# A change to a kernel

A Trainium2 kernel in raw Bass. Each change is traced through the code before it is run; then its result is given, and at the end why.

## The inputs

From the reference program:

~~~python
kernel_name = 'mk_flamingo_gated_d1_seqx_r4_a47b34'
~~~

The reference program's inputs, by name, type and shape:

~~~text
x: float32 [8, 100, 256]
ctx_1024: float32 [8, 361, 256]
g_xattn: float32 [1]
g_ffn: float32 [1]
L0_xattn_wq_w: float32 [256, 256]
L0_xattn_wk_w: float32 [256, 256]
L0_xattn_wv_w: float32 [256, 256]
L0_xattn_dense_w: float32 [256, 256]
L0_xattn_wq_b: float32 [256]
L0_xattn_wk_b: float32 [256]
L0_xattn_wv_b: float32 [256]
L0_xattn_dense_b: float32 [256]
L0_ffn_w1: float32 [1024, 256]
L0_ffn_b1: float32 [1024]
L0_ffn_w2: float32 [256, 1024]
L0_ffn_b2: float32 [256]
~~~

## The kernel

This version passes the check below. Parts that the changes do not touch are left out, as marked.

~~~python
from contextlib import ExitStack
import numpy as np
import concourse.bass as bass
from concourse import mybir
F32 = mybir.dt.float32
BF16 = mybir.dt.bfloat16
I32 = mybir.dt.int32
ALU = mybir.AluOpType
ACT = mybir.ActivationFunctionType
AX_X = mybir.AxisListType.X
NB, LQ, D = 8, 100, 256
LK, NH, DH = 361, 16, 16
F = 1024
P = 128
CH = D // P
FCH = F // P
KEYS = [121, 120, 120]
KOFF = [0, 121, 241]
NC = len(KEYS)
G = 4
UNITS = (NH // G) * NC
KQ = LK + LQ
EPS = 1e-5
SCALE = DH ** -0.5
TWO_ONES = float(np.array([0x3F803F80], np.uint32).view(np.float32)[0])
ROUND = 1.5 * 2.0 ** 23
QMAX = 127.0
TERMS = [(0, 0), (0, 1), (0, 2), (1, 0), (1, 1), (2, 0)]
NT = len(TERMS)
TR = NT * DH
# ... lines 31 to 36 stand in the diff
    ctx = ExitStack()
    with ctx:
        def sb(name, shape, dt=F32):
            return ctx.enter_context(nc.sbuf_tensor(name, shape, dt))
        def pb(name, shape, dt=F32):
            return ctx.enter_context(nc.psum_tensor(name, shape, dt))
        def sem(name):
            return ctx.enter_context(nc.semaphore(name))
        def pair(name):
            return [sem(f"{name}{n}") for n in range(2)]
# ... lines 47 to 53 stand in the diff
        w1_sb = sb("w1_sb", [P, CH, F])
        w2_sb = sb("w2_sb", [P, FCH, D])
# ... lines 56 to 67 stand in the diff
        ident = sb("ident", [P, P])
        identb = sb("identb", [P, P], BF16)
        ones = sb("ones", [P, P])
        bst = sb("bst", [LQ, NB, 6])
        mv = sb("mv", [LQ, NB, 2])
        ve = sb("ve", [LQ, NB])
        rstd = sb("rstd", [LQ, NB])
        nt = sb("nt", [LQ, 3, NB])
        xn = sb("xn", [LQ, D])
        xnT = sb("xnT", [P, CH, LQ])
        kqf = sb("kqf", [P, CH * KQ])
        res = sb("res", [P, CH * KQ])
        parts = sb("parts", [P, 3, CH * KQ], BF16)
        stk_k_flat = sb("stk_k", [TR + MR, RING * NH * LK], BF16)
        stk_k = stk_k_flat[:, :].rearrange("r (o h k) -> r o h k", o=RING, h=NH)
        stk_q = sb("stk_q", [TR + MR, RING, NH, LQ], BF16)
# ... lines 84 to 89 stand in the diff
        rden = sb("rden", [LQ, NH])
        cn = sb("cn", [LQ, D])
        cnT = sb("cnT", [P, CH, LQ])
        wsum = sb("wsum", [P, 2])
        wmean = sb("wmean", [P, 2])
        wscale = sb("wscale", [P, 2])
        wdeq = sb("wdeq", [P, 2])
        wjunk = sb("wjunk", [P, CH * F])
        wt = sb("wt", [P, 2, CH * F])
# ... lines 99 to 112 left out
        q1T = sb("q1T", [P, CH, LQ], BF16)
# ... lines 114 to 118 left out
        q2T = sb("q2T", [P, FCH, LQ], BF16)
        xb2 = sb("xb2", [LQ, 2, D])
        yo = sb("yo", [LQ, 2, D])
        ps_t = pb("ps_t", [P, 2, 512])
# ... lines 123 to 137 stand in the diff
        tanh_done = sem("tanh_done")
# ... lines 139 to 145 stand in the diff
        dve = sem("dve")
        pool = sem("pool")
        xn_ready = sem("xn_ready")
        p0_done = sem("p0_done")
        r1_done = sem("r1_done")
# ... lines 151 to 159 stand in the diff
        pv_done = sem("pv_done")
        raw_done = sem("raw_done")
        full = pair("full")
        free = pair("free")
# ... lines 164 to 171 left out
        y_ready = sem("y_ready")
        K0_AT, XT_AT, K1_AT, Q_AT = 3, 3, 4, 4
# ... lines 174 to 179 stand in the diff
            def __init__(self, n, base):
                self.n, self.base = n, base
                self.kqv = n + 2 < NB
                self.maxs = -1 <= n < NB - 1
                self.attn = 0 <= n < NB
                self.up = 0 <= n - 1 < NB
# ... lines 186 to 193 stand in the diff
            def bank(self, name):
                return (self.base + self.names.index(name)) % 2
            def before(self, name):
                return (self.base + self.names.index(name)) // 2
            def step_before(self):
                return (self.base - 1) % 2, (self.base - 1) // 2 + 1
        STEPS, at = [], 0
# ... lines 201 to 206 left out
        def take(eng, st, name):
            wait(eng, free[st.bank(name)], st.before(name))
            return ps_m[st.bank(name)]
        def given(eng, st, name):
            eng.wait_ge(full[st.bank(name)], st.before(name) + 1)
            return ps_m[st.bank(name)]
        def rows_of(part, of):
            return [t for t, term in enumerate(TERMS) if term[of] == part]
        def wait_stacks(eng, b):
            eng.wait_ge(stacked[b % RING], STACKS * (b // RING + 1))
        block = ctx.enter_context(nc.Block())
        @block.sync
# ... lines 219 to 232 stand in the diff
                    sp.wait_ge(t_full, UNITS * (b - RING + 1))
                for t in rows_of(part, 0):
                    sp.dma_start(stk_k[t:TR:NT, b % RING].rearrange("d h k -> d (h k)"), parts[:, part, 0:CH * LK]
                                 ).then_inc(stacked[b % RING], 16)
                for t in rows_of(part, 1):
                    sp.dma_start(stk_q[t:TR:NT, b % RING].rearrange("d h k -> d (h k)"), parts[:, part, CH * LK:CH * KQ]
                                 ).then_inc(stacked[b % RING], 16)
            def maxima(b, st):
                sp.wait_ge(free[st.bank("mT")], st.before("mT") + 1)
# ... lines 242 to 259 stand in the diff
                    sp.dma_start(out[b - 2], yo[:, b % 2]).then_inc(out_done[b % 2], 16)
            for st in STEPS:
# ... lines 262 to 265 left out
        def _(gp):
            n = [0]
            def link(ins):
# ... lines 269 to 280 stand in the diff
            gp.wait_ge(consts, 2)
            def residue(b, part):
                if part == 1:
                    gp.wait_ge(p0_done, b + 1)
                    nc.gpsimd.tensor_tensor(res[:, :], kqf[:, :], parts[:, 0], ALU.subtract).then_inc(r1_done, 1)
# ... lines 286 to 301 stand in the diff
            def up(b):
                gp.wait_ge(factors, b + 1)
                link(nc.gpsimd.tensor_scalar(xq[:, :], xc[:, :], fq[:, 0:1], ROUND, ALU.mult, ALU.add))
                nc.gpsimd.tensor_scalar(q1[:, :], xq[:, :], 1.0, -ROUND, ALU.mult, ALU.add).then_inc(q1_ready, 1)
            def down(b):
                gp.wait_ge(hq_ready, b + 1)
# ... lines 308 to 330 stand in the diff
        def _(act):
            act.sem_inc(exp_done, 2)
            act.sem_inc(raw_done, 1)
            def k_evict(b, st, c):
                ps = given(act, st, f"K{c}")
                if c == 0:
                    wait(act, r1_done, b)
                nc.scalar.activation(kqf[:, c * LK:(c + 1) * LK], ps[:, 0:LK], ACT.Identity,
                                     bias=col_sb[:, 0, c:c + 1]).then_inc(free[st.bank(f"K{c}")], 1)
            def q_evict(b, st):
                ps = given(act, st, "Q")
                nc.scalar.activation(kqf[:, CH * LK:CH * LK + LQ], ps[:, 0:LQ], ACT.Identity, bias=col_sb[:, 1, 0:1])
                nc.scalar.activation(kqf[:, CH * LK + LQ:CH * KQ], ps[:, LQ:2 * LQ], ACT.Identity,
                                     bias=col_sb[:, 1, 1:2]).then_inc(free[st.bank("Q")], 1)
            def xT_evict(b, st):
                ps = given(act, st, "xT")
                nc.scalar.activation(xnT[:, :, :], ps[:, 0:CH * LQ].rearrange("p (c q) -> p c q", c=CH),
                                     ACT.Copy).then_inc(free[st.bank("xT")], 1)
            def part0(b, st):
                act.wait_ge(free[st.bank("Q")], st.before("Q") + 1)
                act.wait_ge(free[st.bank("K1")], st.before("K1") + 1)
                before = b - 1
                if b != 0:
                    wait_stacks(act, before)
                nc.scalar.activation(parts[:, 0], kqf[:, :], ACT.Copy).then_inc(p0_done, 1)
            def part1(b):
                act.wait_ge(r1_done, b + 1)
                nc.scalar.activation(parts[:, 1], res[:, :], ACT.Copy).then_inc(p1_done, 1)
            def exps(b, u):
                c = u % NC
                act.wait_ge(t_full, UNITS * b + u + 1)
# ... lines 362 to 368 stand in the diff
                ps = given(act, st, "q1T").bitcast(BF16)
                nc.scalar.activation(q1T[:, :, :], ps[:, 0:CH * LQ].rearrange("p (c q) -> p c q", c=CH),
                                     ACT.Copy).then_inc(free[st.bank("q1T")], 1)
# ... lines 372 to 378 left out
            def to_steps(b):
                act.wait_ge(factors, b + 2)
                nc.scalar.activation(hq[:, :], hg[:, :], ACT.Copy, scale=fq[:, 1:2], bias=ROUND).then_inc(hq_ready, 1)
            def q2T_evict(st):
# ... lines 383 to 394 stand in the diff
                        xT_evict(b + 2, st)
                    if st.kqv and u == Q_AT:
# ... lines 397 to 407 left out
                if st.attn:
                    act.wait_ge(pv_done, 3 + UNITS * (b + 1))
                    nc.scalar.activation(raw[:, :, :], ps_o[:, 0:NH // G * LQ].rearrange("p (g q) -> p g q", q=LQ),
                                         ACT.Copy).then_inc(raw_done, 1)
                if st.up:
                    gelu(b - 1, st)
# ... lines 414 to 427 stand in the diff
        @block.vector
        def _(dv):
            n = [0]
            def link(ins, between=None):
                n[0] += 1
                ins.then_inc(dve, 1)
                if between:
                    between()
                dv.wait_ge(dve, n[0])
            V = nc.vector
            def rsqrt(y, v, t0, t1, between=None):
                link(V.tensor_scalar(y.bitcast(I32), v.bitcast(I32), -0.5, float(0x5F3759DF), ALU.mult, ALU.add), between)
                for _ in range(3):
# ... lines 441 to 455 stand in the diff
                V.tensor_scalar(xn[:, :], x_sb[:, b, :],
                                mv[:, b, 0:1], rstd[:, b:b + 1], ALU.subtract, ALU.mult).then_inc(xn_ready, 1)
            def maxes(b, lo, hi):
                for s in range(lo, hi):
                    dv.wait_ge(s_full, NH * b + s + 1)
                    V.reduce_max(mx[:, s:s + 1], ps_s[0:LQ, s % 3, 0:LK], AX_X).then_inc(s_read, 1)
            def minus_max(b):
                dv.wait_ge(s_read, NH * (b + 1))
# ... lines 464 to 478 stand in the diff
                    last = V.tensor_tensor(
                        va[0:KEYS[c], b % 2, c, :, 0:DH],
                        ps[0:KEYS[c], (c % 2) * D:(c % 2) * D + D].rearrange("k (h d) -> k h d", d=DH),
                        bv[0:KEYS[c], :].rearrange("k (h d) -> k h d", d=DH), ALU.add)
                last.then_inc(free[st.bank(name)], 1)
            def normalize(b, st):
                ps = given(dv, st, "rawT")[0:LQ, :].rearrange("q (s e) -> q s e", e=32)
                link(V.reciprocal(rden[:, :], ps[:, :, DH]))
                V.tensor_tensor(cn[:, :].rearrange("q (s d) -> q s d", d=DH), ps[:, :, 0:DH],
# ... lines 488 to 495 stand in the diff
                n[0] += 1
                V.bn_stats(bstf[:, :], x1[:, b % 2]).then_inc(dve, 1)
# ... lines 498 to 513 left out
            def scales(up, down, between):
# ... lines 515 to 519 left out
                V.scalar_tensor_tensor(out=dq[:, o], in0=am[:, o], scalar=1e-5 / QMAX, in1=wdeq[0:LQ, o],
                                       op0=ALU.max, op1=ALU.mult)
                V.scalar_tensor_tensor(out=fq[:, o], in0=inv[:, o], scalar=QMAX * 1e5, in1=rs[:, o],
# ... lines 523 to 528 stand in the diff
            def result(b, st):
                ps = given(dv, st, "y")
                if b >= 2:
                    dv.wait_ge(out_done[b % 2], 16 * (b // 2))
                V.scalar_tensor_tensor(out=yo[:, b % 2], in0=ps[0:LQ, 0:D], scalar=dq[:, 1:2], in1=xb2[:, b % 2],
# ... lines 534 to 541 stand in the diff
                    place[0] += 1
                    if st.up and at_ == 0:
# ... lines 544 to 547 left out
                    elif st.up and at_ == 2:
                        V.reduce_max(big[:, 0:1], xc[:, :], AX_X, apply_absolute_value=True)
                    elif 0 <= at_ - QUIET < early:
# ... lines 551 to 571 stand in the diff
                for job, after in (("h0", HEADS_BY[H0_AT + 1]), ("h1", HEADS_BY[H1_AT + 1]), ("", NH)):
                    if st.maxs:
                        maxes(b + 1, done, after)
# ... lines 575 to 580 stand in the diff
                    values(b + 1, st, "V01")
                if st.attn:
# ... lines 583 to 592 left out
                    result(b - 2, st)
                if st.attn:
# ... lines 595 to 607 stand in the diff
        def _(pe):
            MM = nc.tensor.matmul
            pe.sem_inc(pv_done, 3)
            def xT(b, st):
                ps = take(pe, st, "xT")
                pe.wait_ge(xn_ready, b + 1)
                for c in range(CH):
                    last = nc.tensor.transpose(ps[:, c * LQ:(c + 1) * LQ], xn[:, c * P:(c + 1) * P], ident[0:LQ, 0:LQ])
                last.then_inc(full[st.bank("xT")], 1)
# ... lines 617 to 622 stand in the diff
                              start=(c == 0), stop=(c == CH - 1))
# ... lines 624 to 629 stand in the diff
                        last = MM(ps[:, half * LQ:(half + 1) * LQ], w_sb[:, 0, c, half * P:(half + 1) * P],
                                  xnT[:, c, :], start=(c == 0), stop=(c == CH - 1))
                last.then_inc(full[st.bank("Q")], 1)
# ... lines 633 to 638 stand in the diff
                              w_sb[:, 2, c, :], start=(c == 0), stop=(c == CH - 1))
                if k != 0:
                    last.then_inc(full[st.bank(name)], 1)
            def scores_q(b, lo, hi):
                for s in range(lo, hi):
                    if s == 0:
                        wait_stacks(pe, b)
# ... lines 646 to 651 stand in the diff
                nc.tensor.transpose(ps.bitcast(BF16)[0:MR * NH, 0:LQ], nm[:, :, :].rearrange("q m s -> q (m s)"),
# ... lines 653 to 659 stand in the diff
                    s = g * G + j
                    last = MM(ps_t[0:KEYS[c], u % 2, j * LQ:(j + 1) * LQ],
# ... lines 662 to 664 left out
            def mix(b, u, st):
                g, c = u // NC, u % NC
                if u == 0:
# ... lines 668 to 675 stand in the diff
                              pr[0:KEYS[c], u % 3, j * LQ:(j + 1) * LQ], start=(c == 0), stop=(c == NC - 1))
                last.then_inc(pv_done, 1)
# ... lines 678 to 683 left out
            def cnT_(b, st):
                ps = take(pe, st, "cnT")
                pe.wait_ge(free[st.bank("rawT")], st.before("rawT") + 1)
                for c in range(CH):
                    last = nc.tensor.transpose(ps[:, c * LQ:(c + 1) * LQ], cn[:, c * P:(c + 1) * P], ident[0:LQ, 0:LQ])
# ... lines 689 to 694 stand in the diff
                last.then_inc(full[st.bank("dense")], 1)
            def up_T(b, st):
# ... lines 697 to 700 left out
                last.then_inc(full[st.bank("q1T")], 1)
            def up_mm(b, st, half):
                ps = take(pe, st, f"h{half}")
# ... lines 704 to 710 stand in the diff
                last.then_inc(full[st.bank(f"h{half}")], 1)
            def down_T(b, st):
                ps = take(pe, st, "q2T").bitcast(BF16)
                pe.wait_ge(q2_ready, b + 1)
                for c in range(FCH):
                    last = nc.tensor.transpose(ps[:, c * LQ:(c + 1) * LQ], q2[:, c * P:(c + 1) * P], identb[0:LQ, 0:LQ])
# ... lines 717 to 738 stand in the diff
                        mix(b, u - 1, st)
                    if st.up and u == st.place(Q1T_AT):
# ... lines 741 to 750 left out
                if st.attn:
# ... lines 752 to 759 stand in the diff
                    rawT(b, st)
# ... lines 761 to 764 left out
                if st.down:
# ... lines 766 to 779 stand in the diff
def kernel(x, ctx_1024, g_xattn, g_ffn, L0_xattn_wq_w, L0_xattn_wk_w, L0_xattn_wv_w, L0_xattn_dense_w,
# ... lines 781 to 786 left out
    sd = np.array([head_of(s) * DH + d for s in range(NH) for d in range(DH)])
    def columns(w):
        return w.T.reshape(w.shape[1] // P, P, w.shape[0]).transpose(1, 0, 2)
    arrays = {
        "x": a["x"],
        "ctxT": a["ctx_1024"].transpose(0, 2, 1).reshape(NB, CH, P, LK).transpose(0, 2, 1, 3),
        "wT": np.stack([columns(a["L0_xattn_wq_w"][kq]), columns(a["L0_xattn_wk_w"][kq]),
                        columns(a["L0_xattn_wv_w"][sd]), columns(a["L0_xattn_dense_w"][:, sd])], axis=1),
# ... lines 795 to 802 stand in the diff
    ins = [nc.dram_tensor(k, arrays[k].shape, mybir.dt.from_np(arrays[k].dtype), kind="ExternalInput").ap() for k in IN]
# ... lines 804 to 807 left out
~~~

## The check

Each version is built for the chip and then run in the instruction-level simulator with its race detector on. The run must end, and the outputs must be finite and agree with the reference within bounds. A version can fail by a data race, a semaphore race, a deadlock, NaN or inf, wrong values, a read of memory that it has not written, or a refusal by the build. The simulator fills memory that was never written with NaN and refuses most reads of bytes that still belong to an earlier tile. The race detector takes semaphore waits and drains, with what follows from them, as order. Queue order serves between TensorE's matmuls and transposes, except in the row-tile case below; on another engine it does not order a compute instruction's write after an earlier compute instruction's read, whatever the distance. It also counts as data races, when nothing orders them, two engines on one PSUM bank and 32-partition quadrant, reads included; two matmuls from different row tiles of one tiling mode into one bank and quadrant; and two Pool instructions in which different Q7 cores both read or both write the same 16 partitions, the cores being counted from each operand's start partition. A wait on an engine's compute instruction covers its earlier compute instructions. Most reads of SBUF or PSUM bytes last written under another tensor's name are refused, padding included.

## Change 1, to the kernel above

~~~diff
--- before.py
+++ after.py
@@ -31,6 +31,9 @@
 MR = 2
 RING = 3
 STACKS = 16 * 2 * NT
+HALF = NH // 2
+R1 = 3 * D + 2
+WARM = 9
 def head_of(s):
     return (s % 2) * (NH // 2) + s // 2
 def build(nc, x, ctxT, wT, w1T, w2T, cols, rows, out):
@@ -47,7 +50,7 @@
         def ring(name):
             return [sem(f"{name}{n}") for n in range(RING)]
         x_sb = sb("x_sb", [LQ, NB, D])
-        xb = sb("xb", [LQ, NB, D])
+        xb = sb("xb", [LQ, 2, D])
         x1 = sb("x1", [LQ, 2, D])
         ctx_sb = sb("ctx_sb", [P, RING, CH, LK])
         w_sb = sb("w_sb", [P, 4, CH, D])
@@ -56,12 +59,12 @@
         w1q = sb("w1q", [P, CH, F], BF16)
         w2q = sb("w2q", [P, FCH, D], BF16)
         col_sb = sb("col_sb", [P, 2, CH])
-        row_sb = sb("row_sb", [P, 3 * D + F + 2])
+        row_sb = sb("row_sb", [P, R1 + F])
         bv = row_sb[:, 0:D]
         bd = row_sb[:, D:2 * D]
         b2 = row_sb[:, 2 * D:3 * D]
-        b1 = row_sb[:, 3 * D:3 * D + F]
-        gates = row_sb[:, 3 * D + F:3 * D + F + 2]
+        gates = row_sb[:, 3 * D:R1]
+        b1 = row_sb[:, R1:R1 + F]
         tg = sb("tg", [P, 2])
         bdg = sb("bdg", [P, D])
         b2g = sb("b2g", [P, D])
@@ -84,6 +87,8 @@
         mx = sb("mx", [LQ, NH])
         nm = sb("nm", [LQ, MR, NH], BF16)
         nmT = sb("nmT", [MR * NH, LQ], BF16)
+        nmh = sb("nmh", [LQ, 2, MR, HALF], BF16)
+        nmhT = sb("nmhT", [MR * HALF, 2, LQ], BF16)
         va = sb("va", [KEYS[0], 2, NC, NH, 32])
         pr = sb("pr", [KEYS[0], 3, G * LQ])
         raw = sb("raw", [P, NH // G, LQ])
@@ -123,15 +128,16 @@
         ps_s = pb("ps_s", [P, 3, 512])
         ps_o = pb("ps_o", [P, 512])
         ps_m = [pb(f"ps_m{n}", [P, 512]) for n in range(2)]
-        s_x = sem("s_x")
-        s_wqk = sem("s_wqk")
-        s_wvd = sem("s_wvd")
+        s_x = [sem(f"s_x{n}") for n in range(3)]
+        s_wq, s_wk, s_wv, s_wd = sem("s_wq"), sem("s_wk"), sem("s_wv"), sem("s_wd")
         s_col = sem("s_col")
         s_row = sem("s_row")
+        s_b1 = sem("s_b1")
         s_w1 = sem("s_w1")
         s_w2 = sem("s_w2")
         ctx_loaded = ring("ctx_loaded")
         out_done = pair("out_done")
+        ones_made = sem("ones_made")
         ident_made = sem("ident_made")
         consts = sem("consts")
         x_stats = sem("x_stats")
@@ -139,7 +145,6 @@
         bias_gated = sem("bias_gated")
         xb_done = sem("xb_done")
         w_abs = sem("w_abs")
-        w_sum = sem("w_sum")
         w_scaled = sem("w_scaled")
         w_ternary = sem("w_ternary")
         w_bounded = sem("w_bounded")
@@ -151,9 +156,15 @@
         p1_done = sem("p1_done")
         p2_done = sem("p2_done")
         stacked = ring("stacked")
+        k0_part = sem("k0_part")
+        k0_res = sem("k0_res")
+        k0_part1 = sem("k0_part1")
+        k0_part2 = sem("k0_part2")
+        first_max = sem("first_max")
         s_full = sem("s_full")
         s_read = sem("s_read")
         nm_ready = sem("nm_ready")
+        nm0_ready = sem("nm0_ready")
         max_loaded = ring("max_loaded")
         t_full = sem("t_full")
         exp_done = sem("exp_done")
@@ -174,6 +185,7 @@
         P0_AT, STEPS_AT, P1_AT = 5, 5, 8
         Q1T_AT, H0_AT, H1_AT, Q2T_AT, V0_AT, V1_AT = 6, 7, 8, 10, 11, 11
         LATER = 2
+        WABS0_AT, WS0_AT, WABS1_AT, WS1_AT = 8, 10, 1, 4
         HEADS_BY = [0, 0, 0, 1, 3, 3, 5, 7, 10, 10, 10, 13, 16]
         EARLY, QUIET = 3, 3
         class Step:
@@ -186,8 +198,9 @@
                 self.down = 0 <= n - 2 < NB
                 kqv, up, down, maxs, attn = self.kqv, self.up, self.down, self.maxs, self.attn
                 self.names = [name for name, there in [
-                    ("K0", kqv), ("K1", kqv and not attn), ("xT", kqv), ("K1", kqv and attn), ("Q", kqv),
-                    ("q1T", up), ("h0", up), ("h1", up), ("q2T", down), ("mT", maxs), ("V01", maxs),
+                    ("K0", kqv), ("K1", kqv and n == -1), ("xT", kqv), ("K1", kqv and n != -1), ("Q", kqv),
+                    ("ws1", n == 1), ("q1T", up), ("h0", up), ("h1", up), ("q2T", down), ("V01", n == -1),
+                    ("mT0", n == -1), ("ws0", n == 0), ("mT", maxs), ("V01", maxs and n != -1),
                     ("rawT", attn), ("V2", maxs), ("cnT", attn), ("y", down), ("dense", attn)] if there]
             def place(self, unit):
                 return unit if self.maxs else min(unit + LATER, UNITS - 1)
@@ -219,14 +232,30 @@
         def _(sp):
             def load_ctx(b):
                 sp.dma_start(ctx_sb[:, b % RING], ctxT[b]).then_inc(ctx_loaded[b % RING], 16)
-            sp.dma_start(w_sb[:, 1], wT[:, 1]).then_inc(s_wqk, 16)
+            sp.dma_start(x_sb[:, 0], x[0]).then_inc(s_x[0], 16)
+            sp.dma_start(w_sb[:, 1], wT[:, 1]).then_inc(s_wk, 16)
             load_ctx(0)
-            sp.dma_start(x_sb[:, :, :], x.rearrange("b q d -> q b d")).then_inc(s_x, 16)
-            sp.dma_start(col_sb[:, :, :], cols).then_inc(s_col, 16)
-            sp.dma_start(w_sb[:, 0], wT[:, 0]).then_inc(s_wqk, 16)
+            sp.dma_start(w_sb[:, 0], wT[:, 0]).then_inc(s_wq, 16)
+            sp.dma_start(x_sb[:, 1], x[1]).then_inc(s_x[1], 16)
             load_ctx(1)
-            sp.dma_start(w_sb[:, 2:4], wT[:, 2:4]).then_inc(s_wvd, 16)
-            sp.dma_start(row_sb[:, :], rows.partition_broadcast(P)).then_inc(s_row, 16)
+            sp.dma_start(w_sb[:, 2], wT[:, 2]).then_inc(s_wv, 16)
+            def first_stack():
+                def k_rows(part):
+                    for t in rows_of(part, 0):
+                        sp.dma_start(stk_k[t:TR:NT, 0].rearrange("d h k -> d (h k)"), parts[:, part, 0:CH * LK]
+                                     ).then_inc(stacked[0], 16)
+                sp.wait_ge(k0_part, 2)
+                k_rows(0)
+                sp.wait_ge(k0_part1, 2)
+                k_rows(1)
+                sp.wait_ge(k0_part2, 2)
+                k_rows(2)
+                sp.wait_ge(p2_done, 1)
+                for t in rows_of(2, 1):
+                    sp.dma_start(stk_q[t:TR:NT, 0].rearrange("d h k -> d (h k)"), parts[:, 2, CH * LK:CH * KQ]
+                                 ).then_inc(stacked[0], 16)
+                sp.dma_start(row_sb[:, 0:R1], rows[0:R1].partition_broadcast(P)).then_inc(s_row, 16)
+                sp.dma_start(x_sb[:, 2:NB], x[2:NB].rearrange("b q d -> q b d")).then_inc(s_x[2], 16)
             def stack(b, part):
                 sp.wait_ge((p0_done, p1_done, p2_done)[part], b + 1)
                 if part == 0 and b >= RING:
@@ -242,18 +271,24 @@
                 sp.dma_start(stk_q[TR:TR + MR, b % RING], nmT[:, :]).then_inc(max_loaded[b % RING], 16)
             def step(st):
                 b = st.n
-                if 2 <= b + 3 < NB:
-                    if b >= 0:
-                        sp.wait_ge(full[STEPS[b + 1].bank("V2")], STEPS[b + 1].before("V2") + 1)
+                if b == -2:
+                    first_stack()
+                    return
+                if b >= 0 and b + 3 < NB:
+                    sp.wait_ge(full[STEPS[b + 1].bank("V2")], STEPS[b + 1].before("V2") + 1)
                     load_ctx(b + 3)
                 if st.kqv:
                     stack(b + 2, 0)
+                    if b == -1:
+                        load_ctx(2)
                     stack(b + 2, 1)
                     stack(b + 2, 2)
-                if b == -2:
+                if b == -1:
                     sp.dma_start(w1_sb[:, :, :], w1T).then_inc(s_w1, 16)
+                    sp.dma_start(w_sb[:, 3], wT[:, 3]).then_inc(s_wd, 16)
                     sp.dma_start(w2_sb[:, :, :], w2T).then_inc(s_w2, 16)
-                if st.maxs:
+                    sp.dma_start(row_sb[:, R1:R1 + F], rows[R1:R1 + F].partition_broadcast(P)).then_inc(s_b1, 16)
+                if st.maxs and b >= 0:
                     maxima(b + 1, st)
                 if st.down:
                     sp.wait_ge(y_ready, b - 1)
@@ -269,12 +304,13 @@
                 n[0] += 1
                 ins.then_inc(pool, 1)
                 gp.wait_ge(pool, n[0])
+            nc.gpsimd.memset(ones[:, :], 1.0).then_inc(ones_made, 1)
+            gp.wait_ge(ones_made, 1)
             link(nc.gpsimd.memset(ident[:, :], 0.0))
             link(nc.gpsimd.affine_select(out=ident[:, :], in_=ident[:, :], compare_op=ALU.not_equal, fill=1.0,
                                          base=0, pattern=[[-1, P]], channel_multiplier=1))
             nc.gpsimd.tensor_copy(identb[:, :], ident[:, :]).then_inc(ident_made, 1)
-            nc.gpsimd.memset(ones[:, :], 1.0).then_inc(ident_made, 1)
-            gp.wait_ge(ident_made, 2)
+            gp.wait_ge(ident_made, 1)
             nc.gpsimd.memset(stk_k_flat[TR:TR + MR, :].bitcast(F32), TWO_ONES).then_inc(consts, 1)
             gp.wait_ge(consts, 1)
             nc.gpsimd.memset(va[:, :, :, :, DH:32], 1.0).then_inc(consts, 1)
@@ -286,16 +322,21 @@
                 else:
                     gp.wait_ge(p1_done, b + 1)
                     nc.gpsimd.tensor_tensor(parts[:, 2], res[:, :], parts[:, 1], ALU.subtract).then_inc(p2_done, 1)
-            def ternary(last):
-                for k, w, wq in ((0, w1_sb, w1q), (1, w2_sb, w2q)):
-                    w, wq = (a[:, :, :].rearrange("p c f -> p (c f)") for a in (w, wq))
-                    if not last:
-                        gp.wait_ge(w_scaled, 1)
-                        nc.gpsimd.tensor_scalar(wt[:, k], w, wscale[:, k:k + 1], ROUND, ALU.mult, ALU.add
-                                                ).then_inc(w_ternary, 1)
-                    else:
-                        gp.wait_ge(w_bounded, k + 1)
-                        nc.gpsimd.tensor_scalar(wq, wt[:, k], 1.0, -ROUND, ALU.mult, ALU.add).then_inc(w_ternary, 1)
+            def ternary(k, last):
+                w, wq = ((w1_sb, w1q), (w2_sb, w2q))[k]
+                w, wq = (a[:, :, :].rearrange("p c f -> p (c f)") for a in (w, wq))
+                if not last:
+                    gp.wait_ge(w_scaled, k + 1)
+                    nc.gpsimd.tensor_scalar(wt[:, k], w, wscale[:, k:k + 1], ROUND, ALU.mult, ALU.add
+                                            ).then_inc(w_ternary, 1)
+                else:
+                    gp.wait_ge(w_bounded, k + 1)
+                    nc.gpsimd.tensor_scalar(wq, wt[:, k], 1.0, -ROUND, ALU.mult, ALU.add).then_inc(w_ternary, 1)
+            def x_bias(b):
+                if b == 0:
+                    gp.wait_ge(bias_gated, 2)
+                gp.wait_ge(s_x[min(b, 2)], 16)
+                nc.gpsimd.tensor_tensor(xb[:, b % 2], x_sb[:, b], bdg[0:LQ, :], ALU.add).then_inc(xb_done, 1)
             def x1_bias(b):
                 gp.wait_ge(mean_ready, b + 1)
                 nc.gpsimd.tensor_tensor(xb2[:, b % 2], x1[:, b % 2], b2g[0:LQ, :], ALU.add).then_inc(xb2_ready, 1)
@@ -308,23 +349,24 @@
                 nc.gpsimd.tensor_scalar(q2[:, :], hq[:, :], 1.0, -ROUND, ALU.mult, ALU.add).then_inc(q2_ready, 1)
             def step(st):
                 b = st.n
-                if b == 0:
-                    ternary(False)
                 if st.up:
                     x1_bias(b - 1)
+                if 1 <= b <= 2:
+                    ternary(b - 1, True)
+                if st.attn and b != 0:
+                    x_bias(b)
+                if st.up:
                     up(b - 1)
-                if st.kqv:
+                if st.kqv and b != -2:
                     residue(b + 2, 1)
-                if b == 0:
-                    ternary(True)
                 if st.down:
                     down(b - 2)
-                if st.kqv:
+                if st.kqv and b != -2:
                     residue(b + 2, 2)
-                if b == -1:
-                    gp.wait_ge(bias_gated, 1)
-                    nc.gpsimd.tensor_tensor(xb[:, :, :], x_sb[:, :, :], bdg[0:LQ, None, :].to_broadcast([LQ, NB, D]),
-                                            ALU.add).then_inc(xb_done, 1)
+                if b == 0:
+                    x_bias(b)
+                if 0 <= b <= 1:
+                    ternary(b, False)
             for st in STEPS:
                 step(st)
         @block.scalar
@@ -362,7 +404,25 @@
                 act.wait_ge(pv_done, UNITS * b + u + 1)
                 nc.scalar.activation(pr[0:KEYS[c], u % 3, :], ps_t[0:KEYS[c], u % 2, 0:G * LQ], ACT.Exp,
                                      scale=SCALE).then_inc(exp_done, 1)
+            def first_part1(half):
+                act.wait_ge(k0_res, half + 1)
+                at_ = slice(half * LK, (half + 1) * LK)
+                nc.scalar.activation(parts[:, 1, at_], res[:, at_], ACT.Copy).then_inc(k0_part1, 1)
+            def first_q_rows(part):
+                act.wait_ge((p0_done, p1_done)[part], 1)
+                for t in rows_of(part, 1):
+                    act.dma_start(stk_q[t:TR:NT, 0].rearrange("d h k -> d (h k)"), parts[:, part, CH * LK:CH * KQ]
+                                  ).then_inc(stacked[0], 16)
+            def first_maxima(st, half):
+                name = "mT" if half else "mT0"
+                ps = given(act, st, name).bitcast(BF16)
+                nc.scalar.activation(nmhT[:, half, :], ps[0:MR * HALF, 0:LQ], ACT.Copy
+                                     ).then_inc(free[st.bank(name)], 1)
+                act.wait_ge(free[st.bank(name)], st.before(name) + 1)
+                act.dma_start(stk_q[TR:TR + MR, 0, half * HALF:(half + 1) * HALF], nmhT[:, half, :]
+                              ).then_inc(max_loaded[0] if half else first_max, 16)
             def magnitudes(k, w, n):
+                act.wait_ge((s_w1, s_w2)[k], 16)
                 wait(act, w_abs, k)
                 nc.scalar.activation(wjunk[:, 0:n], w, ACT.Abs, accum_out=wsum[:, k:k + 1]).then_inc(w_abs, 1)
             def q1T_evict(st):
@@ -383,12 +443,39 @@
                 ps = given(act, st, "q2T").bitcast(BF16)
                 nc.scalar.activation(q2T[:, :, :], ps[:, 0:FCH * LQ].rearrange("p (c q) -> p c q", c=FCH),
                                      ACT.Copy).then_inc(free[st.bank("q2T")], 1)
+            def first_step(st):
+                k_evict(0, st, 0)
+                xT_evict(0, st)
+                first_part1(0)
+                k_evict(0, st, 1)
+                q_evict(0, st)
+                first_part1(1)
+                first_q_rows(0)
+                first_q_rows(1)
+            def second_step(st):
+                k_evict(1, st, 0)
+                k_evict(1, st, 1)
+                xT_evict(1, st)
+                q_evict(1, st)
+                part0(1, st)
+                part1(1)
+                first_maxima(st, 0)
+                first_maxima(st, 1)
+                act.wait_ge(s_row, 16)
+                nc.scalar.activation(tg[:, :], gates, ACT.Tanh).then_inc(tanh_done, 1)
             def step(st):
                 b = st.n
+                if not (st.attn or st.up or st.down):
+                    (first_step if b == -2 else second_step)(st)
+                    return
                 for u in range(UNITS):
                     if st.attn:
                         exps(b, u)
-                    for half, at_ in enumerate((K0_AT, K1_AT if st.attn else K0_AT)):
+                    if b == 0 and u == WABS0_AT:
+                        magnitudes(0, w1_sb[:, :, :].rearrange("p c f -> p (c f)"), CH * F)
+                    if b == 1 and u == WABS1_AT:
+                        magnitudes(1, w2_sb[:, :, :].rearrange("p c f -> p (c f)"), FCH * D)
+                    for half, at_ in enumerate((K0_AT, K1_AT)):
                         if st.kqv and u == at_:
                             k_evict(b + 2, st, half)
                     if st.kqv and u == XT_AT:
@@ -414,14 +501,9 @@
                     squares(b - 1)
                 if st.down and not st.attn:
                     q2T_evict(st)
-                if b == -2:
-                    act.wait_ge(s_row, 16)
-                    nc.scalar.activation(tg[:, :], gates, ACT.Tanh).then_inc(tanh_done, 1)
-                if b == -1:
-                    act.wait_ge(s_w1, 16)
-                    magnitudes(0, w1_sb[:, :, :].rearrange("p c f -> p (c f)"), CH * F)
-                    act.wait_ge(s_w2, 16)
-                    magnitudes(1, w2_sb[:, :, :].rearrange("p c f -> p (c f)"), FCH * D)
+            act.dma_start(col_sb[:, :, :], cols).then_inc(s_col, 16)
+            act.wait_ge(ones_made, 1)
+            nc.scalar.activation(tg[:, :], ones[:, 0:2], ACT.Exp)
             act.wait_ge(s_col, 16)
             for st in STEPS:
                 step(st)
@@ -441,15 +523,17 @@
                     link(V.scalar_tensor_tensor(out=t0, in0=y, scalar=-0.5, in1=v, op0=ALU.mult, op1=ALU.mult), between)
                     link(V.tensor_tensor(t1, t0, y, ALU.mult), between)
                     link(V.scalar_tensor_tensor(out=y, in0=t1, scalar=1.5, in1=y, op0=ALU.add, op1=ALU.mult), between)
-            dv.wait_ge(s_x, 16)
-            for b in range(NB):
-                V.bn_stats(bst[:, b, :], x_sb[:, b, :]).then_inc(x_stats, 1)
-            for b in range(NB):
-                dv.wait_ge(x_stats, b + 1)
-                last = V.bn_aggr(mv[:, b, :], bst[:, b, :])
-            link(last)
-            link(V.tensor_scalar(ve[:, :], mv[:, :, 1], EPS, None, ALU.add))
-            rsqrt(rstd[:, :], ve[:, :], nt[:, 0, :], nt[:, 1, :])
+            def stats(lo, hi):
+                dv.wait_ge(s_x[min(lo, 2)], 16)
+                for b in range(lo, hi):
+                    V.bn_stats(bst[:, b, :], x_sb[:, b, :]).then_inc(x_stats, 1)
+                for b in range(lo, hi):
+                    dv.wait_ge(x_stats, b + 1)
+                    last = V.bn_aggr(mv[:, b, :], bst[:, b, :])
+                link(last)
+                o = slice(lo, hi)
+                link(V.tensor_scalar(ve[:, o], mv[:, o, 1], EPS, None, ALU.add))
+                rsqrt(rstd[:, o], ve[:, o], nt[:, 0, o], nt[:, 1, o])
             def norm(b):
                 if b != 0:
                     dv.wait_ge(p0_done, b)
@@ -464,15 +548,24 @@
                 link(V.tensor_scalar(nm[:, 0, :], mx[:, :], -1.0, None, ALU.mult))
                 V.scalar_tensor_tensor(out=nm[:, 1, :], in0=mx[:, :], scalar=-1.0, in1=nm[:, 0, :],
                                        op0=ALU.mult, op1=ALU.subtract).then_inc(nm_ready, 1)
+            def first_minus_max(half):
+                dv.wait_ge(s_read, HALF * (half + 1))
+                at_ = slice(half * HALF, (half + 1) * HALF)
+                link(V.tensor_scalar(nmh[:, half, 0, :], mx[:, at_], -1.0, None, ALU.mult))
+                V.scalar_tensor_tensor(out=nmh[:, half, 1, :], in0=mx[:, at_], scalar=-1.0, in1=nmh[:, half, 0, :],
+                                       op0=ALU.mult, op1=ALU.subtract).then_inc(nm_ready if half else nm0_ready, 1)
             def mT_evict(b, st):
                 ps = given(dv, st, "mT")
                 before = b - 1
-                if b != 0:
+                if b >= 2:
                     dv.wait_ge(max_loaded[before % RING], 16 * (before // RING + 1))
                 V.tensor_copy(nmT[:, :], ps.bitcast(BF16)[0:MR * NH, 0:LQ]).then_inc(free[st.bank("mT")], 1)
             def values(b, st, name):
                 ps = given(dv, st, name)
                 chunks = (0, 1) if name == "V01" else (2,)
+                if b == 0:
+                    dv.wait_ge(s_row, 16)
+                    dv.wait_ge(consts, 2)
                 if b >= 2:
                     dv.wait_ge(pv_done, 3 + UNITS * (b - 1))
                 for c in chunks:
@@ -488,8 +581,9 @@
                                 rden[:, :, None].to_broadcast([LQ, NH, DH]), ALU.mult).then_inc(free[st.bank("rawT")], 1)
             def residual(b, st):
                 ps = given(dv, st, "dense")
+                dv.wait_ge(xb_done, b + 1)
                 V.scalar_tensor_tensor(out=x1[:, b % 2], in0=ps[0:LQ, 0:D], scalar=tg[0:LQ, 0:1],
-                                       in1=xb[:, b, :],
+                                       in1=xb[:, b % 2],
                                        op0=ALU.mult, op1=ALU.add).then_inc(free[st.bank("dense")], 1)
                 dv.wait_ge(free[st.bank("dense")], st.before("dense") + 1)
             def up_stats(b, between):
@@ -523,6 +617,8 @@
                                        op0=ALU.min, op1=ALU.mult).then_inc(factors, 1)
             def hidden(st, half):
                 ps = given(dv, st, f"h{half}")
+                if st.n == 1:
+                    dv.wait_ge(s_b1, 16)
                 at_ = slice(half * (F // 2), (half + 1) * (F // 2))
                 V.scalar_tensor_tensor(out=hb[:, at_], in0=ps[0:LQ, :], scalar=dq[:, 0:1], in1=b1[0:LQ, at_],
                                        op0=ALU.mult, op1=ALU.add).then_inc(free[st.bank(f"h{half}")], 1)
@@ -534,8 +630,69 @@
                                        op0=ALU.mult, op1=ALU.add).then_inc(free[st.bank("y")], 1)
                 dv.wait_ge(free[st.bank("y")], st.before("y") + 1)
                 dv.sem_inc(y_ready, 1)
+            def first_split(st):
+                def of(name):
+                    dv.wait_ge(free[st.bank(name)], st.before(name) + 1)
+                k = [slice(half * LK, (half + 1) * LK) for half in range(CH)]
+                q = slice(CH * LK, CH * KQ)
+                for half in range(CH):
+                    of(f"K{half}")
+                    V.tensor_copy(parts[:, 0, k[half]], kqf[:, k[half]]).then_inc(k0_part, 1)
+                    dv.wait_ge(k0_part, half + 1)
+                    V.tensor_tensor(res[:, k[half]], kqf[:, k[half]], parts[:, 0, k[half]], ALU.subtract
+                                    ).then_inc(k0_res, 1)
+                    if half == 0:
+                        dv.wait_ge(k0_part1, 1)
+                        V.tensor_tensor(parts[:, 2, k[0]], res[:, k[0]], parts[:, 1, k[0]], ALU.subtract
+                                        ).then_inc(k0_part2, 1)
+                of("Q")
+                V.tensor_copy(parts[:, 0, q], kqf[:, q]).then_inc(p0_done, 1)
+                dv.wait_ge(p0_done, 1)
+                V.tensor_tensor(res[:, q], kqf[:, q], parts[:, 0, q], ALU.subtract).then_inc(r1_done, 1)
+                dv.wait_ge(r1_done, 1)
+                V.tensor_copy(parts[:, 1, q], res[:, q]).then_inc(p1_done, 1)
+                dv.wait_ge(k0_part1, 2)
+                V.tensor_tensor(parts[:, 2, k[1]], res[:, k[1]], parts[:, 1, k[1]], ALU.subtract
+                                ).then_inc(k0_part2, 1)
+                dv.wait_ge(p1_done, 1)
+                V.tensor_tensor(parts[:, 2, q], res[:, q], parts[:, 1, q], ALU.subtract).then_inc(p2_done, 1)
+            def first_step(st):
+                stats(0, 1)
+                norm(0)
+                first_split(st)
+            def second_step(st):
+                stats(1, 2)
+                norm(1)
+                values(0, st, "V01")
+                maxes(0, 0, HALF)
+                first_minus_max(0)
+                maxes(0, HALF, NH)
+                first_minus_max(1)
+                values(0, st, "V2")
+                stats(2, NB)
+                dv.wait_ge(tanh_done, 1)
+                V.tensor_scalar(bdg[:, :], bd, tg[:, 0:1], None, ALU.mult).then_inc(bias_gated, 1)
+                V.tensor_scalar(b2g[:, :], b2, tg[:, 1:2], None, ALU.mult).then_inc(bias_gated, 1)
+            def weight_scale(k, st):
+                ps = given(dv, st, f"ws{k}")
+                o = slice(k, k + 1)
+                V.tensor_scalar(wmean[:, o], ps[:, 0:1], 1.0 / (F * D), 1e-5, ALU.mult, ALU.max
+                                ).then_inc(free[st.bank(f"ws{k}")], 1)
+                dv.wait_ge(free[st.bank(f"ws{k}")], st.before(f"ws{k}") + 1)
+                if k == 0:
+                    link(V.tensor_copy(wdeq[:, o], wmean[:, o]))
+                else:
+                    link(V.tensor_tensor(wdeq[:, o], wmean[:, o], tg[:, 1:2], ALU.mult))
+                V.reciprocal(wscale[:, o], wmean[:, o]).then_inc(w_scaled, 1)
+            def bounded(k):
+                dv.wait_ge(w_ternary, 2 * k + 1)
+                V.tensor_scalar(wt[:, k], wt[:, k], ROUND + 1.0, ROUND - 1.0, ALU.min, ALU.max
+                                ).then_inc(w_bounded, 1)
             def step(st):
                 b, place = st.n, [0]
+                if not (st.attn or st.up or st.down):
+                    (first_step if b == -2 else second_step)(st)
+                    return
                 early = EARLY if st.maxs and (st.up or st.down) else 0
                 def between():
                     at_ = place[0]
@@ -551,21 +708,12 @@
                         maxes(b + 1, at_ - QUIET, at_ - QUIET + 1)
                 if st.kqv and not st.up:
                     norm(b + 2)
-                if b == -1:
-                    dv.wait_ge(s_row, 16)
-                    dv.wait_ge(consts, 2)
-                    dv.wait_ge(tanh_done, 1)
-                    V.tensor_scalar(bdg[:, :], bd, tg[:, 0:1], None, ALU.mult).then_inc(bias_gated, 1)
-                    V.tensor_scalar(b2g[:, :], b2, tg[:, 1:2], None, ALU.mult).then_inc(bias_gated, 1)
-                if b == 0:
-                    for k in range(2):
-                        dv.wait_ge(w_ternary, k + 1)
-                        V.tensor_scalar(wt[:, k], wt[:, k], ROUND + 1.0, ROUND - 1.0, ALU.min, ALU.max
-                                        ).then_inc(w_bounded, 1)
                 if st.down:
                     down_stats(b - 2, st.up)
                 if st.up:
                     up_stats(b - 1, between)
+                if 1 <= b <= 2:
+                    bounded(b - 1)
                 if st.up or st.down:
                     scales(st.up, st.down, between)
                 done = early
@@ -575,6 +723,8 @@
                     done = after
                     if job in st.names:
                         hidden(st, int(job[1]))
+                    if job == "h1" and 0 <= b <= 1:
+                        weight_scale(b, st)
                 if st.maxs:
                     minus_max(b + 1)
                     mT_evict(b + 1, st)
@@ -595,13 +745,6 @@
                     residual(b, st)
                 if st.down and not st.attn:
                     result(b - 2, st)
-                if b == -1:
-                    dv.wait_ge(w_sum, 1)
-                    link(V.tensor_scalar(wmean[:, :], ps_o[:, 0:2], 1.0 / (F * D), 1e-5, ALU.mult, ALU.max))
-                    link(V.tensor_copy(wdeq[:, 0:1], wmean[:, 0:1]))
-                    link(V.tensor_tensor(wdeq[:, 1:2], wmean[:, 1:2], tg[:, 1:2], ALU.mult))
-                    V.reciprocal(wscale[:, :], wmean[:, :]).then_inc(w_scaled, 1)
-                    dv.wait_ge(xb_done, 1)
             for st in STEPS:
                 step(st)
         @block.tensor
@@ -617,6 +760,8 @@
             def keys(b, st, half):
                 ps = take(pe, st, f"K{half}")
                 if half == 0:
+                    if b == 0:
+                        pe.wait_ge(s_wk, 16)
                     pe.wait_ge(ctx_loaded[b % RING], 16 * (b // RING + 1))
                 for c in range(CH):
                     last = MM(ps[:, 0:LK], w_sb[:, 1, c, half * P:(half + 1) * P], ctx_sb[:, b % RING, c, :],
@@ -624,6 +769,8 @@
                 last.then_inc(full[st.bank(f"K{half}")], 1)
             def queries(b, st):
                 ps = take(pe, st, "Q")
+                if b == 0:
+                    pe.wait_ge(s_wq, 16)
                 pe.wait_ge(free[st.bank("xT")], st.before("xT") + 1)
                 for half in range(CH):
                     for c in range(CH):
@@ -633,6 +780,8 @@
             def values(b, st, k):
                 name = "V2" if k == 2 else "V01"
                 ps = take(pe, st, name) if k != 1 else ps_m[st.bank(name)]
+                if b == 0 and k == 0:
+                    pe.wait_ge(s_wv, 16)
                 at_ = (k % 2) * D
                 for c in range(CH):
                     last = MM(ps[0:KEYS[k], at_:at_ + D], ctx_sb[:, b % RING, c, KOFF[k]:KOFF[k] + KEYS[k]],
@@ -646,6 +795,16 @@
                     wait(pe, s_read, NH * b + max(s - 2, 0))
                     MM(ps_s[0:LQ, s % 3, 0:LK], stk_q[0:TR, b % RING, s, :], stk_k[0:TR, b % RING, s, :],
                        start=True, stop=True).then_inc(s_full, 1)
+            def first_mT(st, half):
+                name = "mT" if half else "mT0"
+                ps = take(pe, st, name)
+                pe.wait_ge(nm_ready if half else nm0_ready, 1)
+                nc.tensor.transpose(ps.bitcast(BF16)[0:MR * HALF, 0:LQ], nmh[:, half].rearrange("q m s -> q (m s)"),
+                                    identb[0:LQ, 0:LQ]).then_inc(full[st.bank(name)], 1)
+            def weight_sum(k, st):
+                ps = take(pe, st, f"ws{k}")
+                pe.wait_ge(w_abs, k + 1)
+                MM(ps[:, 0:1], ones[:, :], wsum[:, k:k + 1], start=True, stop=True).then_inc(full[st.bank(f"ws{k}")], 1)
             def mT(b, st):
                 ps = take(pe, st, "mT")
                 pe.wait_ge(nm_ready, b + 1)
@@ -653,7 +812,9 @@
                                     identb[0:LQ, 0:LQ]).then_inc(full[st.bank("mT")], 1)
             def scores_k(b, u):
                 g, c = u // NC, u % NC
-                if u == 0:
+                if u == 0 and b == 0:
+                    pe.wait_ge(first_max, 16)
+                elif u == (UNITS // 2 if b == 0 else 0):
                     pe.wait_ge(max_loaded[b % RING], 16 * (b // RING + 1))
                 pe.wait_ge(exp_done, UNITS * b + u + 1)
                 for j in range(G):
@@ -668,8 +829,6 @@
                     pe.wait_ge(raw_done, b + 1)
                     bank, count = st.step_before()
                     pe.wait_ge(free[bank], count)
-                    if b == 0:
-                        pe.wait_ge(w_scaled, 1)
                 pe.wait_ge(exp_done, 2 + UNITS * b + u + 1)
                 for j in range(G):
                     last = MM(ps_o[32 * j:32 * j + 32, g * LQ:(g + 1) * LQ], va[0:KEYS[c], b % 2, c, g * G + j, :],
@@ -689,6 +848,8 @@
                 last.then_inc(full[st.bank("cnT")], 1)
             def dense(b, st):
                 ps = take(pe, st, "dense")
+                if b == 0:
+                    pe.wait_ge(s_wd, 16)
                 pe.wait_ge(free[st.bank("cnT")], st.before("cnT") + 1)
                 for c in range(CH):
                     last = MM(ps[0:LQ, 0:D], cnT[:, c, :], w_sb[:, 3, c, :], start=(c == 0), stop=(c == CH - 1))
@@ -704,7 +865,7 @@
                 if half == 0:
                     pe.wait_ge(free[st.bank("q1T")], st.before("q1T") + 1)
                     if b == 0:
-                        pe.wait_ge(w_ternary, 4)
+                        pe.wait_ge(w_ternary, 2)
                 for c in range(CH):
                     last = MM(ps[0:LQ, :], q1T[:, c, :], w1q[:, c, half * (F // 2):(half + 1) * (F // 2)],
                               start=(c == 0), stop=(c == CH - 1))
@@ -717,22 +878,51 @@
                 last.then_inc(full[st.bank("q2T")], 1)
             def down_mm(st):
                 ps = take(pe, st, "y")
+                if st.n == 2:
+                    pe.wait_ge(w_ternary, 4)
                 pe.wait_ge(free[st.bank("q2T")], st.before("q2T") + 1)
                 for c in range(FCH):
                     last = MM(ps[0:LQ, 0:D], q2T[:, c, :], w2q[:, c, :], start=(c == 0), stop=(c == FCH - 1))
                 last.then_inc(full[st.bank("y")], 1)
+            def first_step(st):
+                for _ in range(WARM):
+                    MM(ps_t[:, 0, 0:P], ones[:, :], ones[:, :], start=True, stop=True)
+                pe.wait_ge(ident_made, 1)
+                keys(0, st, 0)
+                xT(0, st)
+                keys(0, st, 1)
+                queries(0, st)
+            def second_step(st):
+                keys(1, st, 0)
+                keys(1, st, 1)
+                xT(1, st)
+                queries(1, st)
+                values(0, st, 0)
+                values(0, st, 1)
+                scores_q(0, 0, HALF + 2)
+                first_mT(st, 0)
+                scores_q(0, HALF + 2, NH)
+                first_mT(st, 1)
+                values(0, st, 2)
             def step(st):
                 b = st.n
+                if not (st.attn or st.up or st.down):
+                    (first_step if b == -2 else second_step)(st)
+                    return
                 for u in range(UNITS):
                     if st.attn:
                         scores_k(b, u)
-                    for half, at_ in enumerate((K0_AT, K1_AT if st.attn else K0_AT)):
+                    for half, at_ in enumerate((K0_AT, K1_AT)):
                         if st.kqv and u == at_:
                             keys(b + 2, st, half)
                     if st.kqv and u == XT_AT:
                         xT(b + 2, st)
                     if st.kqv and u == Q_AT:
                         queries(b + 2, st)
+                    if b == 1 and u == WS1_AT:
+                        weight_sum(1, st)
+                    if b == 0 and u == WS0_AT:
+                        weight_sum(0, st)
                     if st.maxs and st.attn:
                         scores_q(b + 1, HEADS_BY[u], HEADS_BY[u + 1])
                     if st.attn and u > 0:
@@ -752,8 +942,6 @@
                     mix(b, UNITS - 1, st)
                 if st.maxs and V1_AT == UNITS:
                     values(b + 1, st, 1)
-                if st.maxs and not st.attn:
-                    scores_q(b + 1, 0, NH)
                 if st.maxs:
                     mT(b + 1, st)
                 if st.attn:
@@ -766,14 +954,7 @@
                     down_mm(st)
                 if st.attn:
                     dense(b, st)
-                if b == -2:
-                    pe.wait_ge(s_wvd, 16)
-                if b == -1:
-                    pe.wait_ge(consts, 2)
-                    pe.wait_ge(w_abs, 2)
-                    MM(ps_o[:, 0:2], ones[:, :], wsum[:, :], start=True, stop=True).then_inc(w_sum, 1)
-            pe.wait_ge(ident_made, 2)
-            pe.wait_ge(s_wqk, 32)
+            pe.wait_ge(ones_made, 1)
             for st in STEPS:
                 step(st)
 IN = ["x", "ctxT", "wT", "w1T", "w2T", "cols", "rows"]
@@ -795,8 +976,8 @@
         "w1T": columns(a["L0_ffn_w1"]),
         "w2T": columns(a["L0_ffn_w2"]),
         "cols": np.stack([a["L0_xattn_wk_b"][kq].reshape(CH, P).T, a["L0_xattn_wq_b"][kq].reshape(CH, P).T], axis=1),
-        "rows": np.concatenate([a["L0_xattn_wv_b"][sd], a["L0_xattn_dense_b"], a["L0_ffn_b2"], a["L0_ffn_b1"],
-                                a["g_xattn"], a["g_ffn"]]),
+        "rows": np.concatenate([a["L0_xattn_wv_b"][sd], a["L0_xattn_dense_b"], a["L0_ffn_b2"], a["g_xattn"],
+                                a["g_ffn"], a["L0_ffn_b1"]]),
     }
     arrays = {k: np.ascontiguousarray(v) for k, v in arrays.items()}
     nc = bacc.Bacc("TRN2", target_bir_lowering=False, num_devices=1)
~~~

### Trace

1. Inventory, in diff order.
- Constants HALF = 8, R1 = 770, WARM = 9. `xb` shrinks to 2 slots; `row_sb` is reordered with b1 last; `nmh` and `nmhT` are new.
- Semaphores: `s_x` is split in 3, the weight loads in 4, and `s_b1`, `ones_made`, `k0_*`, `first_max`, `nm0_ready` are new. `w_sum` is gone.
- `Step.names`: V01 and mT0 for n=-1, `ws0` for n=0, `ws1` for n=1 between Q and q1T, all on the two `ps_m` banks.
- SP: `first_stack`, reordered loads.
- Pool: ones first, `ternary(k, last)` split over steps 0 to 2, `x_bias(b)` per batch.
- ACT: `first_part1`, `first_q_rows`, `first_maxima`, two prologue steps, `magnitudes` at (0, u=8) and (1, u=1), early Exp into `tg`.
- DVE: `stats`, `first_split`, `first_minus_max`, prologue steps, `weight_scale`, `bounded`.
- PE: weight waits per user, `first_mT`, `weight_sum`, warm matmuls, split max wait. Host: `rows` reordered.

2. Rows order. Host: wv_b, dense_b, b2, g_xattn, g_ffn, b1. Device: `gates = row_sb[:, 3 * D:R1]` = 768:770, `b1` = 770:1794. They agree. Users: gates wait `s_row` on ACT, `bv` on DVE waits `s_row`, b1 in `hidden` waits `s_b1` at st.n == 1.

3. Do the stack counts of batch 0 reach STACKS = 192? SP sends K rows 3 + 2 + 1 and one Q row (part 2); ACT sends Q rows 3 + 2. That is 12 DMAs, 192. Closed.

4. `first_split` order. K0: copy to parts 0, wait `k0_part` 1, subtract into res, `k0_res` 1; ACT waits `k0_res` 1, writes parts 1, `k0_part1` 1; DVE waits that before parts 2. K1's part 2 waits `k0_part1` 2. Q uses p0_done, r1_done, p1_done with DVE's own waits. ACT's `k_evict(1, ., 0)` waits r1_done 1, an increment on DVE behind every kqf read. `part0(1)` waits all 192 of `stacked[0]`, which stands behind SP's p2_done wait, so Pool's later res and parts writes follow all batch 0 readers. The increments of p0_done by DVE then ACT, and of r1_done by DVE then Pool, are ordered by the same chain.

5. Prologue banks. n=-2: K0, xT, K1, Q at positions 0 to 3. n=-1: K0, K1, xT, Q, V01, mT0, mT, V2 at 4 to 11. PE's calls in `second_step` follow this order exactly. `scores_q(0, 0, 10)`: s=9 needs s_read 7, and DVE's first `maxes` gives 8. PE then waits nm0_ready, which needs s_read 8. No cycle. In the second half s=10 needs 8, available.

6. Maxima of batch 0. The halves go to heads 0..7 and 8..15; `scores_k` waits `first_max` at u=0 and `max_loaded[0]` 16 at u = 6, where g = 2 and s starts at 8. Consistent. Is PE still ordered after the `consts` memsets, its own wait being removed? DVE waits `consts` 2 in `values(0, st, "V01")` before it issues `first_minus_max(0)`, whose nm0_ready leads through PE and ACT to first_max. Closed. The rewrite of `nmT` for b=1 has no earlier reader, so `b >= 2` suffices.

7. Step 0, base 12: K0 12, xT 13, K1 14, Q 15, ws0 16, mT 17, V01 18, rawT 19, V2 20, cnT 21, dense 22. PE takes ws0 at u=10 after w_abs 1; ACT computes that at u=8 after s_w1. DVE in the job loop does heads up to HEADS_BY[8] = 10, HEADS_BY[9] = 10, then `weight_scale(0, st)`. h0 and h1 are absent from the names here, so no `hidden` stands in front. PE has issued those 10 score heads before u=10. V01 at 18 on bank 0 needs ws0's free, which DVE gives. Step 0 proceeds, and w_scaled becomes 1.

8. Step 1, base 23: K0 23, xT 24, K1 25, Q 26, ws1 27, q1T 28, h0 29, h1 30, and then mT, V01 and the rest. ws1 is 27 % 2 = bank 1, and h0 is 29 % 2 = bank 1. Who frees ws1, and when? PE at u=4 runs `weight_sum(1, st)`: take waits free[1] >= 13, then w_abs 2 (ACT at u=1), and raises full[1] to 14. `place(H0_AT)` = 7 since maxs holds; `up_mm` begins with `ps = take(pe, st, f"h{half}")`, for h0 a wait free[1] >= 29 // 2 = 14. Bank 1's positions 1, 3, ..., 25 give 13 frees; the fourteenth can only be ws1's.

9. The ws1 free is the `then_inc(free[st.bank(f"ws{k}")], 1)` in `weight_scale`. That function is new, so any call must be in the diff, and the only one is `if job == "h1" and 0 <= b <= 1: weight_scale(b, st)`. It stands behind `if job in st.names: hidden(st, int(job[1]))` for job h0 and again for h1. For b=1, `up` is true and both are in the names.

10. DVE for job h0 therefore enters `hidden(st, 0)` and waits full[1] >= 29 // 2 + 1 = 15. Value 14 came from ws1's matmul; 15 comes only from h0's last matmul. PE cannot issue that matmul before free[1] reaches 14, and DVE cannot issue the ws1 eviction before full[1] reaches 15. Can another bank 1 user supply either count? Positions after 29 are themselves gated by later counts, and each use frees once. The cycle does not depend on the unprinted base sum either: ws1 has index 4 and h0 index 6, so they share a bank at any base.

11. Do the left-out lines of `between` escape this? They are unchanged old lines and cannot name the new function. Does DVE reach this point? `up_stats(0, between)`, `bounded(0)` (w_ternary 1 from Pool after w_scaled 1) and `scales` stand before it. Pool's chain w_bounded 1, then `x_bias(1)`, then `up(0)` on factors 1 moves without ws1. So q1_ready is reached, PE takes q1T at 28 on bank 0, and stops at h0. Nothing seen stops the run sooner.

12. Remaining places. w_ternary order is 1 (k0 add), 2 (k0 final), 3 (k1 add), 4 (k1 final), and `up_mm` waiting 2 and `down_mm` waiting 4 match. `xb[:, b % 2]` for b=2 is written after mean_ready 2, past `residual(0)`. `x_stats` counts 1, 2, 8 fit `stats`. The warm matmuls share `ps_t` only with PE writes, before any ACT read. ACT's early Exp into `tg` is overwritten by Tanh only after ACT has waited on its own later increments.

13. Weighing: steps 2 to 7 and 12 show no race on the printed lines. Steps 8 to 10 give a circular wait on every schedule in step n=1: PE's take of h0 needs ws1 evicted, while DVE evicts ws1 only after h0 and h1 are consumed. The forecast is a deadlock there.

Verdict before the run: it deadlocks (chance of passing: 3 in 100).

### Result

The version deadlocked.

~~~text
DeadlockException: Deadlock detected!
simulate(): machine quiescent with 17 timeline(s) still parked — deadlock:
  core 0 I-1202: parked on SemWait { wait: SyncWait { sync_type: semaphore, id: 155, ant_name: Some("full1"), wait_mode: sem_ge_imm, wait_value: Some(15), wait_reg: None }, receive_overhead_ns: 11 }
  core 0 I-122: parked on SemWait { wait: SyncWait { sync_type: semaphore, id: 133, ant_name: Some("p1_done"), wait_mode: sem_ge_imm, wait_value: Some(4), wait_reg: None }, receive_overhead_ns: 0 }
  core 0 I-2333: parked on SemWait { wait: SyncWait { sync_type: semaphore, id: 157, ant_name: Some("free1"), wait_mode: sem_ge_imm, wait_value: Some(14), wait_reg: None }, receive_overhead_ns: 12 }
  core 0 I-271: parked on SemWait { wait: SyncWait { sync_type: semaphore, id: 133, ant_name: Some("p1_done"), wait_mode: sem_ge_imm, wait_value: Some(4), wait_reg: None }, receive_overhead_ns: 35 }
[cut]
~~~

## Trying a fix

Steps 8 to 10 of the trace found this fault. I-1202, `full1` at 15, is the DVE in `hidden` for h0; I-2333, `free1` at 14, is the PE in `take` for h0, lacking ws1's free. The call of `weight_scale` must precede `hidden`. The message is cut; its `p1_done` waits likely follow.

~~~diff
--- before.py
+++ after.py
@@ -722,8 +722,8 @@
                         maxes(b + 1, done, after)
                     done = after
+                    if job == "h0" and 0 <= b <= 1:
+                        weight_scale(b, st)
                     if job in st.names:
                         hidden(st, int(job[1]))
-                    if job == "h1" and 0 <= b <= 1:
-                        weight_scale(b, st)
                 if st.maxs:
                     minus_max(b + 1)
~~~

The DVE passed its ten maxima before parking, and `full1` already holds 14, so `weight_scale` can read ws1, raise `free1` to 14 and admit h0. In step 0 both jobs stop at ten heads, so ws0 keeps its order. `w_scaled` 2 now comes before h0, but Pool takes it only after its linked `up`, which covers `w_ternary` 2. The remaining risk is a later fault, in step 2 or a left-out line, that the deadlock hid. Chance of passing: 85 in 100.

The patched version passed the check.

The run confirms that evicting `ws1` before `hidden` ends the cycle, and that no later fault shows in the check; the patched version was not run on a chip. The patch cures the fault: it only moves one call and adds no wait, so the change stays whole. The ten maxima still precede `weight_scale` in both steps. At b=0 the move alters no order, since h0 and h1 are absent there.

## Why change 1 failed

The rule comes from the code: each bank of `ps_m` has one count of fills and one of frees, so its uses must be evicted in the order of `names`. An engine that waits for a later use of a bank before it evicts an earlier one never gets it. Before the change both weights were summed in `ps_o`, outside this rotation.

A chip would hang too: the waits are unsatisfiable in any timing, which the Trainium skill's page on debugging hangs lists as a cause of hangs. Not run there.

The trace in hindsight. The forecast was right, and steps 8 to 10 decided it; their counts recount correctly. Step 11 rested on the left-out lines of `between`, closing them by the argument that unchanged lines cannot name a new function; the message settles that doubt, as DVE did reach the wait in `hidden`. The pass of the patched version settles for the checker the doubts closed in steps 3 to 7 and 12, among them the 192 count, the split maxima and the `w_ternary` order. No second fault showed.

To carry over. When a new use is inserted into a rotation of shared PSUM banks, list the uses of each bank in order and check that each engine issues its evictions from one bank in that same order, above all where a new eviction stands behind a wait for a later use of the same bank.
